# New order of the Mamba input-projection items, with matching waits on the shared scratch tile, and pacing of the MLP weight loads on the Pool queue

A Trainium2 kernel in raw Bass, reviewed for correctness before it was run.

## The reference

~~~python
import numpy as np
import jax
import jax.numpy as jnp
def _softmax(x, axis=-1):
    return jax.nn.softmax(x, axis=axis)
def _gelu(x):
    return jax.nn.gelu(x, approximate=True)
def _silu(x):
    return jax.nn.silu(x)
def _sigmoid(x):
    return jax.nn.sigmoid(x)
def _layernorm(x, axis=-1, eps=1e-05):
    m = jnp.mean(x, axis=axis, keepdims=True)
    v = jnp.var(x, axis=axis, keepdims=True)
    return (x - m) / jnp.sqrt(v + eps)
def _scatter_add(tgt, idx, src, axis=0):
    return tgt.at[idx].add(src)
def _segment_sum(src, seg, n):
    return jax.ops.segment_sum(src, seg, n)
kernel_name = 'mk_macaron_d1_jaxref_r8_ea59f0'
def setup_inputs(seed: int=0):
    np.random.seed(seed)
    _w = jnp.asarray
    def _L0_attn_setup():
        import jax, jax.numpy as jnp
        import numpy as np
        D_MODEL = 256
        D_INNER = 512
        D_XB = 128
        D_STATE = 16
        D_CONV = 4
        DT_RANK = 128
        INTER = 1024
        EPS = 1e-05
        H = D_INNER // D_STATE
        XB_HEADS = D_XB // D_STATE
        REP = D_INNER // D_XB
        GROUP = D_INNER // H
        BATCH, SEQ = (2, 128)
        def _rmsnorm(x, w):
            return x * jax.lax.rsqrt(jnp.mean(x * x, axis=-1, keepdims=True) + EPS) * w
        def _repeat_kv(x_heads):
            return jnp.repeat(x_heads, REP, axis=2)
        def _mamba_mixer(h, in_proj_w, conv_w, conv_b, dt_proj_w, dt_proj_b, A_log, D_param, out_proj_w):
            b, L, _ = h.shape
            zxbcdt = jnp.einsum('bld,pd->blp', h, in_proj_w)
            z, x, B, C, dt = jnp.split(zxbcdt, np.cumsum([D_INNER, D_XB, D_XB, D_INNER]), axis=-1)
            dt = jax.nn.softplus(jnp.einsum('blr,dr->bld', dt, dt_proj_w) + dt_proj_b)
            A = -jnp.exp(A_log)
            x = _repeat_kv(x.reshape(b, L, XB_HEADS, D_STATE)).reshape(b, L, D_INNER)
            Bh = _repeat_kv(B.reshape(b, L, XB_HEADS, D_STATE))
            Ch = C.reshape(b, L, H, D_STATE)
            xc = jax.lax.conv_general_dilated(x.transpose(0, 2, 1), conv_w, window_strides=(1,), padding=[(D_CONV - 1, 0)], feature_group_count=D_INNER, dimension_numbers=('NCH', 'OIH', 'NCH'))
            x = jax.nn.silu(xc + conv_b[None, :, None]).transpose(0, 2, 1)
            xT = x.transpose(1, 0, 2)
            dtT = dt.transpose(1, 0, 2)
            BT = Bh.transpose(1, 0, 2, 3)
            CT = Ch.transpose(1, 0, 2, 3)
            def step(hstate, inp):
                xt, dtt, Bt, Ct = inp
                dA = jnp.exp(dtt[..., None] * A)
                dBx = (dtt * xt).reshape(b, H, GROUP)[..., None] * Bt[:, :, None, :]
                hstate = dA * hstate + dBx.reshape(b, D_INNER, D_STATE)
                y = jnp.einsum('bhgn,bhn->bhg', hstate.reshape(b, H, GROUP, D_STATE), Ct)
                return (hstate, y.reshape(b, D_INNER))
            h0 = jnp.zeros((b, D_INNER, D_STATE), x.dtype)
            _, ys = jax.lax.scan(step, h0, (xT, dtT, BT, CT))
            y = ys.transpose(1, 0, 2) + x * D_param
            y = y * jax.nn.silu(z)
            return jnp.einsum('bld,md->blm', y, out_proj_w)
        key = jax.random.key(seed)
        ks = jax.random.split(key, 16)
        s = 0.02
        proj_dim = 2 * D_INNER + 2 * D_XB + DT_RANK
        dt = jnp.exp(jax.random.uniform(ks[0], (D_INNER,)) * (np.log(0.1) - np.log(0.001)) + np.log(0.001))
        dt = jnp.clip(dt, 0.0001)
        inv_dt = dt + jnp.log(-jnp.expm1(-dt))
        A = jnp.tile(jnp.arange(1, D_STATE + 1, dtype=jnp.float32)[None, :], (D_INNER, 1))
        return {'hidden_states': jax.random.normal(ks[1], (BATCH, SEQ, D_MODEL), jnp.float32), 'in_proj_w': jax.random.normal(ks[2], (proj_dim, D_MODEL), jnp.float32) * s, 'conv_w': jax.random.normal(ks[3], (D_INNER, 1, D_CONV), jnp.float32) * s, 'conv_b': jnp.zeros((D_INNER,), jnp.float32), 'dt_proj_w': jax.random.normal(ks[4], (D_INNER, DT_RANK), jnp.float32) * s, 'dt_proj_b': inv_dt, 'A_log': jnp.log(A), 'D_param': jnp.ones((D_INNER,), jnp.float32), 'out_proj_w': jax.random.normal(ks[5], (D_MODEL, D_INNER), jnp.float32) * s, 'ln1_w': jnp.ones((D_MODEL,), jnp.float32), 'ln2_w': jnp.ones((D_MODEL,), jnp.float32), 'gate_w': jax.random.normal(ks[6], (INTER, D_MODEL), jnp.float32) * s, 'up_w': jax.random.normal(ks[7], (INTER, D_MODEL), jnp.float32) * s, 'down_w': jax.random.normal(ks[8], (D_MODEL, INTER), jnp.float32) * s}
    _L0_attn_in = _L0_attn_setup()
    def _L0_ffn_setup():
        import jax, jax.numpy as jnp
        import numpy as np
        HID = 256
        N_EXP = 32
        F_EXP = 96
        TOP_K = 6
        F_SH = 192
        B, S = (1, 128)
        key = jax.random.key(seed)
        ks = jax.random.split(key, 8)
        s = 0.02
        return {'hidden_states': jax.random.normal(ks[0], (B, S, HID), dtype=jnp.float32), 'gate_w': jax.random.normal(ks[1], (HID, N_EXP), dtype=jnp.float32) * s, 'wg': jax.random.normal(ks[2], (N_EXP, HID, F_EXP), dtype=jnp.float32) * s, 'wu': jax.random.normal(ks[3], (N_EXP, HID, F_EXP), dtype=jnp.float32) * s, 'wd': jax.random.normal(ks[4], (N_EXP, F_EXP, HID), dtype=jnp.float32) * s, 'sg': jax.random.normal(ks[5], (HID, F_SH), dtype=jnp.float32) * s, 'su': jax.random.normal(ks[6], (HID, F_SH), dtype=jnp.float32) * s, 'sd': jax.random.normal(ks[7], (F_SH, HID), dtype=jnp.float32) * s}
    _L0_ffn_in = _L0_ffn_setup()
    _d = {'L0_attn_hidden_states': _L0_attn_in['hidden_states'], 'L0_attn_in_proj_w': _L0_attn_in['in_proj_w'], 'L0_attn_conv_w': _L0_attn_in['conv_w'], 'L0_attn_conv_b': _L0_attn_in['conv_b'], 'L0_attn_dt_proj_w': _L0_attn_in['dt_proj_w'], 'L0_attn_dt_proj_b': _L0_attn_in['dt_proj_b'], 'L0_attn_A_log': _L0_attn_in['A_log'], 'L0_attn_D_param': _L0_attn_in['D_param'], 'L0_attn_out_proj_w': _L0_attn_in['out_proj_w'], 'L0_attn_ln1_w': _L0_attn_in['ln1_w'], 'L0_attn_ln2_w': _L0_attn_in['ln2_w'], 'L0_attn_gate_w': _L0_attn_in['gate_w'], 'L0_attn_up_w': _L0_attn_in['up_w'], 'L0_attn_down_w': _L0_attn_in['down_w'], 'L0_ffn_gate_w': _L0_ffn_in['gate_w'], 'L0_ffn_wg': _L0_ffn_in['wg'], 'L0_ffn_wu': _L0_ffn_in['wu'], 'L0_ffn_wd': _L0_ffn_in['wd'], 'L0_ffn_sg': _L0_ffn_in['sg'], 'L0_ffn_su': _L0_ffn_in['su'], 'L0_ffn_sd': _L0_ffn_in['sd']}
    _x0 = _d['L0_attn_hidden_states']
    _d['L0_attn_hidden_states'] = jax.random.normal(jax.random.fold_in(jax.random.key(seed), 1), (8, 256, 256), dtype=_x0.dtype)
    del _x0
    return _d
def reference(L0_attn_hidden_states, L0_attn_in_proj_w, L0_attn_conv_w, L0_attn_conv_b, L0_attn_dt_proj_w, L0_attn_dt_proj_b, L0_attn_A_log, L0_attn_D_param, L0_attn_out_proj_w, L0_attn_ln1_w, L0_attn_ln2_w, L0_attn_gate_w, L0_attn_up_w, L0_attn_down_w, L0_ffn_gate_w, L0_ffn_wg, L0_ffn_wu, L0_ffn_wd, L0_ffn_sg, L0_ffn_su, L0_ffn_sd):
    def _L0_attn_ref(hidden_states, in_proj_w, conv_w, conv_b, dt_proj_w, dt_proj_b, A_log, D_param, out_proj_w, ln1_w, ln2_w, gate_w, up_w, down_w):
        import jax, jax.numpy as jnp
        import numpy as np
        D_MODEL = 256
        D_INNER = 512
        D_XB = 128
        D_STATE = 16
        D_CONV = 4
        DT_RANK = 128
        INTER = 1024
        EPS = 1e-05
        H = D_INNER // D_STATE
        XB_HEADS = D_XB // D_STATE
        REP = D_INNER // D_XB
        GROUP = D_INNER // H
        BATCH, SEQ = (2, 128)
        def _rmsnorm(x, w):
            return x * jax.lax.rsqrt(jnp.mean(x * x, axis=-1, keepdims=True) + EPS) * w
        def _repeat_kv(x_heads):
            return jnp.repeat(x_heads, REP, axis=2)
        def _mamba_mixer(h, in_proj_w, conv_w, conv_b, dt_proj_w, dt_proj_b, A_log, D_param, out_proj_w):
            b, L, _ = h.shape
            zxbcdt = jnp.einsum('bld,pd->blp', h, in_proj_w)
            z, x, B, C, dt = jnp.split(zxbcdt, np.cumsum([D_INNER, D_XB, D_XB, D_INNER]), axis=-1)
            dt = jax.nn.softplus(jnp.einsum('blr,dr->bld', dt, dt_proj_w) + dt_proj_b)
            A = -jnp.exp(A_log)
            x = _repeat_kv(x.reshape(b, L, XB_HEADS, D_STATE)).reshape(b, L, D_INNER)
            Bh = _repeat_kv(B.reshape(b, L, XB_HEADS, D_STATE))
            Ch = C.reshape(b, L, H, D_STATE)
            xc = jax.lax.conv_general_dilated(x.transpose(0, 2, 1), conv_w, window_strides=(1,), padding=[(D_CONV - 1, 0)], feature_group_count=D_INNER, dimension_numbers=('NCH', 'OIH', 'NCH'))
            x = jax.nn.silu(xc + conv_b[None, :, None]).transpose(0, 2, 1)
            xT = x.transpose(1, 0, 2)
            dtT = dt.transpose(1, 0, 2)
            BT = Bh.transpose(1, 0, 2, 3)
            CT = Ch.transpose(1, 0, 2, 3)
            def step(hstate, inp):
                xt, dtt, Bt, Ct = inp
                dA = jnp.exp(dtt[..., None] * A)
                dBx = (dtt * xt).reshape(b, H, GROUP)[..., None] * Bt[:, :, None, :]
                hstate = dA * hstate + dBx.reshape(b, D_INNER, D_STATE)
                y = jnp.einsum('bhgn,bhn->bhg', hstate.reshape(b, H, GROUP, D_STATE), Ct)
                return (hstate, y.reshape(b, D_INNER))
            h0 = jnp.zeros((b, D_INNER, D_STATE), x.dtype)
            _, ys = jax.lax.scan(step, h0, (xT, dtT, BT, CT))
            y = ys.transpose(1, 0, 2) + x * D_param
            y = y * jax.nn.silu(z)
            return jnp.einsum('bld,md->blm', y, out_proj_w)
        h = _rmsnorm(hidden_states, ln1_w)
        h = hidden_states + _mamba_mixer(h, in_proj_w, conv_w, conv_b, dt_proj_w, dt_proj_b, A_log, D_param, out_proj_w)
        h2 = _rmsnorm(h, ln2_w)
        mlp = jnp.einsum('bli,di->bld', jax.nn.silu(jnp.einsum('bld,id->bli', h2, gate_w)) * jnp.einsum('bld,id->bli', h2, up_w), down_w)
        return h + mlp
    def _L0_ffn_ref(hidden_states, gate_w, wg, wu, wd, sg, su, sd):
        import jax, jax.numpy as jnp
        import numpy as np
        HID = 256
        N_EXP = 32
        F_EXP = 96
        TOP_K = 6
        F_SH = 192
        B, S = (1, 128)
        orig_shape = hidden_states.shape
        x = hidden_states.reshape(-1, HID)
        scores = jax.nn.sigmoid(x @ gate_w)
        topk_w, topk_i = jax.lax.top_k(scores, TOP_K)
        topk_w = topk_w / (jnp.sum(topk_w, axis=-1, keepdims=True) + 1e-20)
        combine = jnp.sum(jax.nn.one_hot(topk_i, N_EXP, dtype=topk_w.dtype) * topk_w[..., None], axis=1)
        g = jnp.einsum('td,edf->tef', x, wg)
        u = jnp.einsum('td,edf->tef', x, wu)
        act = jax.nn.silu(g) * u
        routed = jnp.einsum('tef,efd,te->td', act, wd, combine)
        routed = routed.reshape(orig_shape)
        shared = jax.nn.silu(hidden_states @ sg) * (hidden_states @ su) @ sd
        return routed + shared
    x = L0_attn_hidden_states
    x = x + 0.5 * _L0_ffn_ref(_layernorm(x, axis=-1), L0_ffn_gate_w, L0_ffn_wg, L0_ffn_wu, L0_ffn_wd, L0_ffn_sg, L0_ffn_su, L0_ffn_sd)
    x = x + _L0_attn_ref(_layernorm(x, axis=-1), L0_attn_in_proj_w, L0_attn_conv_w, L0_attn_conv_b, L0_attn_dt_proj_w, L0_attn_dt_proj_b, L0_attn_A_log, L0_attn_D_param, L0_attn_out_proj_w, L0_attn_ln1_w, L0_attn_ln2_w, L0_attn_gate_w, L0_attn_up_w, L0_attn_down_w)
    x = x + 0.5 * _L0_ffn_ref(_layernorm(x, axis=-1), L0_ffn_gate_w, L0_ffn_wg, L0_ffn_wu, L0_ffn_wd, L0_ffn_sg, L0_ffn_su, L0_ffn_sd)
    return x
_drawn_inputs = setup_inputs
def setup_inputs(seed=0):
    import zlib
    import numpy as np
    out = dict(_drawn_inputs(seed))
    spreads = {'L0_attn_conv_b': (0.0, 0.8),
     'L0_attn_D_param': (1.0, 0.6),
     'L0_attn_ln1_w': (1.0, 0.6),
     'L0_attn_ln2_w': (1.0, 0.6)}
    factors = {'L0_attn_in_proj_w': 8.0,
     'L0_attn_conv_w': 8.0,
     'L0_attn_dt_proj_w': 8.0,
     'L0_attn_dt_proj_b': 8.0,
     'L0_attn_A_log': 8.0,
     'L0_attn_out_proj_w': 8.0,
     'L0_attn_gate_w': 3.026,
     'L0_attn_up_w': 2.982,
     'L0_attn_down_w': 2.981,
     'L0_ffn_gate_w': 8.0,
     'L0_ffn_wg': 8.0,
     'L0_ffn_wu': 8.0,
     'L0_ffn_wd': 8.0,
     'L0_ffn_sg': 5.223,
     'L0_ffn_su': 5.125,
     'L0_ffn_sd': 5.141}
    for name, (base, spread) in spreads.items():
        noise = np.random.default_rng([zlib.crc32(name.encode()), seed]).standard_normal(out[name].shape)
        drawn = base * np.exp(spread * noise) if base else spread * noise
        out[name] = jnp.asarray(drawn.astype(out[name].dtype))
    for name, factor in factors.items():
        out[name] = (out[name] * factor).astype(out[name].dtype)
    return out
~~~

## The kernel before

This version passed the check below.

Parts that the change does not touch are left out, as marked.

~~~python
import concourse.bass as bass
from concourse import mybir
from contextlib import ExitStack
P = 128
SEQ, BATCH, DM = 256, 8, 256
KC = DM // P
EXPERTS, FEXP, TOPK, FSH = 32, 96, 6, 192
DI, NST, DXB, RANK, TAPS = 512, 16, 128, 128, 4
JC = DI // P
INTER = 1024
EPS = 1e-5
ROUTED = EXPERTS * FEXP // P
FFN_CHUNKS = ROUTED + -(-FSH // P)
MLP_CHUNKS = INTER // P
PARTS = 3
TT = SEQ // P
PAIRS = NST // 2
UNITS = JC * PAIRS
SCW = EXPERTS + 2
WSLOTS, MSLOTS, HSLOTS = 2, 3, 3
SIDES, GUBS = 2, 3
GROWS = {
    "load": {"x_loaded": 16},
    "store": {"x2_free": 16},
    **{f"mw{i}": {f"mlp_w{i}": 16} for i in range(MSLOTS)},
    "hx": {"x_hi": 1, "x_split": 1},
    "keep": {"kept": 1},
    "ws": {"w_hi": 1, "w_split": 1},
    "g": {"g_filled": 1, "tanh_done": 1},
    "by_g": {"gated": 1},
    "u": {"u_filled": 1},
    "by_u": {"hidden": 1},
    "gum": {"m_filled": 1, "tanh_done": 1, "gated": 1, "hidden": 1},
    "cmb": {"comb_filled": 1},
    "by_comb": {"weighted": 1},
    "down": {"down_done": 1},
    "end": {"residual": KC},
    "r0": {"r_base": 1},
    "n1c": {"side_filled": 1, "centered": 1, "squared": 1},
    "n1r": {"squared": 1},
    "n2c": {"side_filled": 1, "rooted": 1, "rstd": 1, "normed": 1},
    "n2r": {"side_filled": 1, "rooted": 1, "rstd": 1, "normed": KC},
    "rt1": {"side_filled": 1, "rt_exp": 1, "routing": 19},
    "rt2": {"side_filled": 1, "comb_ready": 1},
    "z": {"side_filled": 1, "z_tanh": 1, "z_done": 1},
    "x_first": {"padded": 1, "side_filled": 1, "x_padded": 1, "conv": 2 * TAPS, "x_tanh": 1,
                "x_done": 1},
    "x": {"side_filled": 1, "x_padded": 1, "conv": 2 * TAPS, "x_tanh": 1, "x_done": 1},
    "split": {"side_filled": 1, "part_hi": 2, "part_rest": 1, "part_mid": 1, "part_lo": 1,
              "stacked": 16 * 4 * PARTS},
    "dt": {"side_filled": 1, "dt_pre": 4, "dt_exp": 1},
    "sp": {"dt_ln": 1, "dt_fix": 4, "dtx": 1, "y_init": JC, "decay_zero": 2},
    **{name: {"b_filled": 1, "c_filled": 1, "decay": 2, "driven": 1, "scanned": 1, "read_out": 1,
              "y_sum": sums} for name, sums in (("unit_first", 0), ("unit", 1), ("unit_last", 3))},
    "yz": {"y_gated": 1},
    "outp": {"side_filled": 1, "mixed": 2},
}
STARTS = {"x2_free": 16}
def kind_of(item):
    if item[0] == "n1":
        return "n1r" if item[1] in ("rms1", "rms2") else "n1c"
    if item[0] == "n2":
        return "n2r" if item[1] in ("rms1", "rms2") else "n2c"
    if item[0] in ("mw", "mwn"):
        return f"mw{item[1] % MSLOTS}"
    if item == ("x", 0):
        return "x_first"
    if item[0] == "unit":
        return {0: "unit_first", PAIRS - 1: "unit_last"}.get(item[1] % PAIRS, "unit")
    return item[0]
def items_of(t):
    first, mamba, mlp, second = (0 <= t - lag < BATCH for lag in range(4))
    following = t + 1 < BATCH
    if t < 0:
        return [("load",), ("n1", "ln1"), ("n2", "ln1"), ("rt1", "f1")]
    hand = ([("hx", "f1")] if first else []) + ([("hx", "f2")] if second else [])
    hand += ([("rt2", "f1")] if first else []) + ([("rt2", "f2")] if second else [])
    keep = ([("keep", "f1")] if first else []) + ([("keep", "f2")] if second else [])
    keep += [("load",)] if following else []
    norms = [("n1", "lnA"), ("n2", "lnA"), ("n1", "rms1"), ("n2", "rms1")] if mamba else []
    project = ([("split", 0), ("split", 1), ("split", 2), ("x", 0), ("x", 1), ("z", 0), ("z", 1),
                ("dt", 0), ("dt", 1), ("sp",)] if mamba else [])
    units = [("unit", u) for u in range(UNITS)] if mamba else []
    last = [("yz",), ("outp",), ("n1", "rms2"), ("n2", "rms2")] if mamba else []
    r0 = [("r0",)] if mamba else []
    ln2 = [("n1", "ln2"), ("n2", "ln2"), ("rt1", "f2")] if mlp else []
    ln1 = [("n1", "ln1"), ("n2", "ln1"), ("rt1", "f1")] if following else []
    scan = spread(units, ln2 + ln1) if units else ln2 + ln1
    ahead = [("mwn", c) for c in range(MSLOTS)] if 0 <= t + 1 - 2 < BATCH else []
    ff = ffn_items(first, second)
    near = len(ff) - 16
    light = r0 + scan + last
    early = hand + keep + norms + project
    if mlp:
        heavy = mlp_items()
        lead = spread(heavy[:-2], early) + heavy[-2:] + ahead
    else:
        lead, light = hand + keep + ahead, norms + project + light
    return lead + ahead_of(ff[:near], light) + ff[near:]
def ahead_of(heavy, light):
    return spread(heavy, light) if len(heavy) >= len(light) else spread(light, heavy)
def mlp_items():
    out = []
    for p in range(MLP_CHUNKS + 2):
        if p < MLP_CHUNKS:
            out.append(("gum", "mlp", p))
        if p >= 2:
            out.append(("down", "mlp", p - 2))
            if p - 2 + MSLOTS < MLP_CHUNKS:
                out.append(("mw", p - 2 + MSLOTS))
    return out + [("end", "mlp")]
def ffn_items(first, second):
    if not (first or second):
        return []
    out = [("ws", c) for c in range(WSLOTS)]
    for p in range(FFN_CHUNKS + 2):
# ... lines 117 to 133 left out
USES = {
    "side": {"n1c": [("centered", 1)], "n2c": [("rooted", 1)],
             "n2r": [("rooted", 1)], "rt1": [("rt_exp", 1)], "rt2": [("comb_ready", 1)],
             "z": [("z_done", 1)], "x": [("x_padded", 1)],
             "x_first": [("x_padded", 1)], "split": [("part_rest", 1)],
             "dt": [("dt_pre", 4)], **{name: [("driven", 1), ("read_out", 1)] for name in ("unit_first", "unit", "unit_last")},
             "outp": [("mixed", 2)]},
    "gub": {"g": [("gated", 1)], "u": [("hidden", 1)], "gum": [("hidden", 1)]},
}
ENDED_BY = {"g": "by_g", "u": "by_u"}
BANKS = {"side": SIDES, "gub": GUBS}
class Ledger:
    def __init__(self, steps, turns, loop_at):
        self.steps, self.loop_at = steps, loop_at
        self.before, self.base = [], []
        self.uses = {pool: [] for pool in USES}
        self.use_base = {pool: [] for pool in USES}
        total, uses = dict(STARTS), dict.fromkeys(USES, 0)
        for n, items in enumerate(steps):
            self.base.append(dict(total))
            local, at, mine = {}, {}, {pool: [] for pool in USES}
            for it in items:
                assert it not in at, it
                at[it] = dict(local)
                for s, k in GROWS[kind_of(it)].items():
                    local[s] = local.get(s, 0) + k
                for pool, table in USES.items():
                    for w, (s, k) in enumerate(table.get(kind_of(it), [])):
                        mine[pool].append((it, w, s, k))
            self.before.append(at)
            times = turns if n == loop_at else 1
            for pool in USES:
                self.uses[pool].append(mine[pool])
                self.use_base[pool].append(uses[pool])
                uses[pool] += len(mine[pool]) * times
                assert n != loop_at or len(mine[pool]) % BANKS[pool] == 0, (pool, len(mine[pool]))
            if n == loop_at:
                self.per_turn = dict(local)
# ... lines 172 to 174 left out
def macaron_kernel(nc, d):
    F32, F32R, BF16 = mybir.dt.float32, mybir.dt.float32r, mybir.dt.bfloat16
    ALU, ACT, AX = mybir.AluOpType, mybir.ActivationFunctionType, mybir.AxisListType
    times = [-1, 0, 1, 2, 3] + list(range(BATCH - 1, BATCH + 3))
    steps = [items_of(t) for t in times]
    LOOP = times.index(3)
    TURNS = BATCH - 1 - 3
# ... lines 182 to 184 left out
    with ctx:
        def sb(name, shape, dt=F32):
            return ctx.enter_context(nc.sbuf_tensor(name, shape, dt))
        def bank(name):
            return ctx.enter_context(nc.psum_tensor(name, [P, 512], F32))
# ... lines 190 to 192 left out
        PROJ = 2 * DI + DI + DXB + RANK
# ... lines 194 to 216 left out
        x_lo = sb("x_lo", [P, KC, 2 * SEQ], F32R)
        xn_mlp = sb("xn_mlp", [P, KC, SEQ])
        comb = sb("comb", [PARTS * EXPERTS, 2 * SEQ], BF16)
        wr = [sb(f"wr{i}", [P, 2, 2, KC, P], F32R) for i in range(WSLOTS)]
        wm = [sb(f"wm{i}", [P, 2 * KC + KC, P]) for i in range(MSLOTS)]
        sq = sb("sq", [P, KC, SEQ])
        rstd = sb("rstd", [P, SEQ])
        hid = [sb(f"hid{i}", [P, 2 * SEQ]) for i in range(HSLOTS)]
        z2 = sb("z2", [P, JC, SEQ])
        xs = sb("xs", [P, JC, SEQ])
        dts = sb("dts", [P, JC, SEQ])
        dtx = sb("dtx", [P, JC, SEQ])
        y = xs
        rn = dts[:, 0:KC, :]
        tmp = sb("tmp", [P, 2, SEQ])
        bst = sb("bst", [PARTS * 32, JC, SEQ], BF16)
        cst = sb("cst", [PARTS * 32, 4, JC, SEQ], BF16)
        ring = sb("ring", [P, 4, 2, SEQ])
        ubuf = ring[:, :, :, :].rearrange("p a b s -> p (a b) s")[:, 0:JC, :]
        lbuf = ring[:, :, :, :].rearrange("p a b s -> p (a b) s")[:, JC:2 * JC, :]
        dtr = ring[:, 3, 1, :]
        ysum = ring[:, 3, :, :]
        xpad = ring[:, :, :, :].rearrange("p a b s -> p (a b s)")[
            :, 0:2 * (SEQ + TAPS - 1)].rearrange("p (h s) -> p h s", h=2)
        decays = sb("decays", [P, 2, 2, SEQ])
        decay = [decays[:, i, :, :] for i in range(2)]
        parts = decays[:, :, :, :].rearrange("p a h s -> p (a h s)").bitcast(BF16)[
            :, 0:PARTS * 2 * SEQ].rearrange("p (a h s) -> p a h s", a=PARTS, h=2)
        sc = sb("sc", [P, TT, SCW])
        rep = sb("rep", [P, TT, SCW])
        top8 = sb("top8", [P, TT, 8])
        e_sc = sb("e_sc", [P, TT, EXPERTS])
        cm = sb("cm", [P, TT, EXPERTS])
        pace = sb("pace", [P, 1])
        csum = sb("csum", [P, TT])
        c3 = {call: sb(f"c3_{call}", [P, TT, PARTS * EXPERTS], BF16) for call in ("f1", "f2")}
        gub = [bank(f"gub{i}") for i in range(GUBS)]
        cmb = bank("cmb")
        acc = [bank(f"acc{i}") for i in range(KC)]
        side = [bank(f"side{i}") for i in range(SIDES)]
        names = sorted({s for g in GROWS.values() for s in g})
        sem = {s: ctx.enter_context(nc.semaphore(s)) for s in names}
        consts = ctx.enter_context(nc.semaphore("consts"))
        w_small = ctx.enter_context(nc.semaphore("w_small"))
        w_mamba = ctx.enter_context(nc.semaphore("w_mamba"))
        w_ffn = [ctx.enter_context(nc.semaphore(f"w_ffn{i}")) for i in range(4)]
        a_exp = ctx.enter_context(nc.semaphore("a_exp"))
        a_ready = ctx.enter_context(nc.semaphore("a_ready"))
        zeroed = ctx.enter_context(nc.semaphore("zeroed"))
        SLICES = [(0, 2), (2, 8), (8, 16), (16, FFN_CHUNKS)]
        block = ctx.enter_context(nc.Block())
        class Step:
            def __init__(self, eng, n, turn):
                self.eng, self.n, self.turn = eng, n, turn
                self.at = led.before[n]
            def t(self):
                return times[self.n] if self.turn is None else self.turn + times[self.n]
            def value(self, s, v):
                if self.turn is None:
                    return v if v > 0 else None
                assert v > 0, s
                return self.turn * led.per_turn.get(s, 0) + v
            def count(self, s, item, k, back=0):
                return self.value(s, led.base[self.n].get(s, 0) + self.at[item].get(s, 0) + k - back)
            def prior(self, s):
                v = led.base[self.n].get(s, 0)
                return self.value(s, v) if v else None
            def use(self, pool, item, w=0):
                mine = led.uses[pool][self.n]
                return led.use_base[pool][self.n] + next(
                    i for i, u in enumerate(mine) if u[0] == item and u[1] == w)
            def side_of(self, item, w=0):
                return side[self.use("side", item, w) % SIDES]
            def gub_of(self, item):
                return gub[self.use("gub", item) % GUBS]
            def last_use(self, pool, item, w=0):
                mine, back = led.uses[pool][self.n], BANKS[pool]
                local = self.use(pool, item, w) - led.use_base[pool][self.n]
                if local >= back:
                    it, _, s, k = mine[local - back]
                    it = (ENDED_BY.get(it[0], it[0]),) + it[1:]
                    return s, self.count(s, it, k)
                n = self.n - 1
                while n >= 0 and len(led.uses[pool][n]) < back:
                    n -= 1
                if n < 0:
                    return None
                s = led.uses[pool][n][local - back][2]
                assert self.n != LOOP or s == mine[local - back][2]
                return s, self.prior(s)
# ... lines 307 to 321 left out
        @block.sync
        def _(sp):
            for name, t in (("mean_w", mean_w), ("ident", ident), ("sel_e", sel_e),
                            ("sel_b", sel_b), ("sel_c", sel_c)):
                sp.dma_start(t[:], d[name]).then_inc(consts, 16)
            for name, t in (("w_router", w_router), ("vecs", vecs), ("lnw", lnw), ("a_log", a_neg)):
                sp.dma_start(t[:], d[name]).then_inc(w_small, 16)
            def ffn_slice(i):
                lo, hi = SLICES[i]
                sp.dma_start(w_gu[:, lo:hi], d["w_gu"][:, lo:hi]).then_inc(w_ffn[i], 16)
                sp.dma_start(w_down[:, lo:hi, :], d["w_down"][:, lo:hi, :]).then_inc(w_ffn[i], 16)
            def do(s, it):
                if it[0] == "load":
                    if s.n > 0:
                        sp.wait_ge(sem["kept"], s.count("kept", ("keep", "f1"), 1))
                    sp.dma_start(xin[:], d["x"][s.t() + 1]).then_inc(sem["x_loaded"], 16)
                    if s.n == 0:
                        for i in range(4):
                            ffn_slice(i)
                        for name, t in (("w_in", w_in), ("w_dt", w_dt), ("w_out", w_out)):
                            sp.dma_start(t[:], d[name]).then_inc(w_mamba, 16)
                if it[0] == "split":
                    if it[1] == 0:
                        if (least := s.prior("c_filled")) is not None:
                            sp.wait_ge(sem["c_filled"], least)
                    sp.wait_ge(sem["part_lo"], s.count("part_lo", it, 1))
                    for q in range(4):
                        for a in range(PARTS):
# ... lines 350 to 353 left out
                            else:
                                j = 2 * (it[1] - 1)
                                dst = cst[rows, q, j:j + 2, :]
                            sp.dma_start(dst, src).then_inc(sem["stacked"], 16)
                if it[0] == "store":
                    sp.wait_ge(sem["residual"], s.count("residual", ("end", "f2"), KC))
                    sp.dma_start(d["out"][s.t() - 3], x2kept[:]).then_inc(sem["x2_free"], 16)
            walk(sp, do)
            sp.wait_ge(sem["x2_free"], STARTS["x2_free"] + 16 * BATCH)
        @block.tensor
        def _(pe):
# ... lines 365 to 379 left out
            def do(s, it):
# ... lines 381 to 395 left out
                elif kind == "gum":
                    c = it[2]
                    if c == 0:
                        pe.wait_ge(sem["normed"], s.prior("normed"))
                    landed = f"mlp_w{c % MSLOTS}"
                    if c < MSLOTS:
                        pe.wait_ge(sem[landed], s.prior(landed))
                    else:
                        pe.wait_ge(sem[landed], s.count(landed, ("mw", c), 16))
                    if (over := s.last_use("gub", it)) is not None:
                        pe.wait_ge(sem[over[0]], over[1])
                    b, w = s.gub_of(it), wm[c % MSLOTS]
                    for half in range(2):
                        for k in range(KC):
# ... lines 410 to 423 left out
                elif kind == "down":
# ... lines 425 to 435 left out
                    for k in range(KC):
                        w = wm[c % MSLOTS][:, 2 * KC + k, :] if mlp else w_down[:, c, k * P:(k + 1) * P]
                        last = mm(acc[k][:, a:b], w, h[:, a:b], start=(c == 0),
                                  stop=(c == (MLP_CHUNKS if mlp else FFN_CHUNKS) - 1))
# ... lines 440 to 475 left out
                elif kind == "rt2":
# ... lines 477 to 483 left out
                    last.then_inc(sem["side_filled"], 1)
                elif kind in ("z", "x", "split"):
                    if kind == "split" and it[1] == 0:
                        pe.wait_ge(sem["normed"], s.count("normed", ("n2", "rms1"), KC))
                        if first_mamba[0]:
# ... lines 489 to 493 left out
                    at = {"z": 2 * it[1] * P, "x": DI + 2 * it[1] * P,
                          "split": 2 * DI + 2 * it[1] * P}[kind]
                    for h in range(2):
                        for k in range(KC):
# ... lines 498 to 500 left out
                    last.then_inc(sem["side_filled"], 1)
                elif kind == "dt":
                    pe.wait_ge(sem["part_hi"], s.count("part_hi", ("split", 0), 2))
                    if (over := s.last_use("side", it)) is not None:
                        pe.wait_ge(sem[over[0]], over[1])
# ... lines 506 to 511 left out
                elif kind == "unit":
                    u = it[1]
                    j, p = u // PAIRS, u % PAIRS
                    if u == 0:
                        pe.wait_ge(sem["stacked"], s.count("stacked", ("split", 2), 16 * 4 * PARTS))
                    if (over := s.last_use("side", it, 0)) is not None:
                        pe.wait_ge(sem[over[0]], over[1])
# ... lines 519 to 544 left out
        def _(act):
            A = nc.scalar.activation
# ... lines 547 to 549 left out
            def do(s, it):
# ... lines 551 to 571 left out
                      scale=0.5).then_inc(sem["tanh_done"], 1)
                elif kind == "n1":
                    src = {"ln1": xc["f1"], "ln2": xc["f2"]}.get(it[1], hn)
                    if kind_of(it) == "n1c":
                        act.wait_ge(sem["centered"], s.count("centered", it, 1))
                    elif it[1] == "rms1":
                        act.wait_ge(sem["normed"], s.count("normed", ("n2", "lnA"), 1))
                    else:
                        act.wait_ge(sem["mixed"], s.count("mixed", ("outp",), 1))
                    A(sq[:], src[:], ACT.Square).then_inc(sem["squared"], 1)
                elif kind == "n2":
                    act.wait_ge(sem["side_filled"], s.count("side_filled", it, 1))
                    A(rstd[:], s.side_of(it)[:, 0:SEQ], ACT.Sqrt,
                      bias=eps_col[:, 0:1]).then_inc(sem["rooted"], 1)
                elif kind == "rt1":
                    act.wait_ge(sem["side_filled"], s.count("side_filled", it, 1))
                    A(e_sc[:], s.side_of(it)[:, 0:TT * EXPERTS].rearrange("p (a e) -> p a e", a=TT),
                      ACT.Exp, scale=-1.0).then_inc(sem["rt_exp"], 1)
                elif kind == "z":
                    act.wait_ge(sem["side_filled"], s.count("side_filled", it, 1))
                    j = 2 * it[1]
                    if j == 0:
                        if (least := s.prior("y_gated")) is not None:
                            act.wait_ge(sem["y_gated"], least)
                    A(z2[:, j:j + 2, :], pair(s.side_of(it)), ACT.Tanh,
                      scale=0.5).then_inc(sem["z_tanh"], 1)
                elif kind == "x":
                    act.wait_ge(sem["side_filled"], s.count("side_filled", it, 1))
                    if it[1] == 0 and (least := s.prior("y_sum")) is not None:
                        act.wait_ge(sem["y_sum"], least)
                    if (least := s.count("conv", it, 0)) is not None:
                        act.wait_ge(sem["conv"], least)
                    A(xpad[:, :, TAPS - 1:], pair(s.side_of(it)), ACT.Copy).then_inc(sem["x_padded"], 1)
                    act.wait_ge(sem["conv"], s.count("conv", it, 2 * TAPS))
                    act.wait_ge(sem["part_lo"], s.count("part_lo", ("split", 2), 1))
                    if (least := s.count("x_done", it, 0)) is not None:
                        act.wait_ge(sem["x_done"], least)
                    A(tmp[:], xs[:, 2 * it[1]:2 * it[1] + 2, :], ACT.Tanh).then_inc(sem["x_tanh"], 1)
                elif kind == "split":
                    act.wait_ge(sem["side_filled"], s.count("side_filled", it, 1))
                    if it[1] == 0 and (least := s.prior("scanned")) is not None:
                        act.wait_ge(sem["scanned"], least)
                    if (least := s.count("stacked", it, 0)) is not None:
                        act.wait_ge(sem["stacked"], least)
                    b = pair(s.side_of(it))
                    if it[1] == 0:
                        A(dtr, b[:, 1, :], ACT.Copy).then_inc(sem["part_hi"], 1)
                        A(parts[:, 0, 0, :], b[:, 0, :], ACT.Copy).then_inc(sem["part_hi"], 1)
                        act.wait_ge(sem["part_rest"], s.count("part_rest", it, 1))
                        A(parts[:, 1, 0, :], tmp[:, 0, :], ACT.Copy).then_inc(sem["part_mid"], 1)
                    else:
                        for h in range(2):
                            A(parts[:, 0, h, :], b[:, h, :], ACT.Copy).then_inc(sem["part_hi"], 1)
                        act.wait_ge(sem["part_rest"], s.count("part_rest", it, 1))
                        A(parts[:, 1, :, :], tmp[:], ACT.Copy).then_inc(sem["part_mid"], 1)
                elif kind == "dt":
                    act.wait_ge(sem["side_filled"], s.count("side_filled", it, 1))
                    if it[1] == 0:
                        act.wait_ge(sem["conv"], s.count("conv", ("x", 1), 2 * TAPS))
                        if (least := s.prior("y_sum")) is not None:
                            act.wait_ge(sem["y_sum"], least)
                        if (least := s.prior("decay")) is not None:
                            act.wait_ge(sem["decay"], least)
                    b = pair(s.side_of(it))
                    for h in range(2):
                        j = 2 * it[1] + h
                        A(ubuf[:, j, :], b[:, h, :], ACT.Abs, bias=vecs[:, j, 1:2]).then_inc(sem["dt_pre"], 1)
                        A(dts[:, j, :], b[:, h, :], ACT.Relu, bias=vecs[:, j, 1:2]).then_inc(sem["dt_pre"], 1)
                    act.wait_ge(sem["dt_pre"], s.count("dt_pre", it, 4))
                    u = ubuf[:, 2 * it[1]:2 * it[1] + 2, :]
                    A(u, u, ACT.Exp, scale=-1.0).then_inc(sem["dt_exp"], 1)
                elif kind == "sp":
                    act.wait_ge(sem["dt_exp"], s.count("dt_exp", ("dt", 1), 1))
                    A(lbuf, ubuf, ACT.Ln, bias=1.0).then_inc(sem["dt_ln"], 1)
                elif kind == "unit":
                    u = it[1]
                    j, p = u // PAIRS, u % PAIRS
                    if u == 0:
                        act.wait_ge(sem["dt_fix"], s.count("dt_fix", ("sp",), 4))
                        if s.n == 2:
                            act.wait_ge(a_ready, 1)
                    if u < 2:
                        act.wait_ge(sem["stacked"], s.count("stacked", ("split", 2), 16 * 4 * PARTS))
                        act.wait_ge(sem["decay_zero"], s.count("decay_zero", ("sp",), 2))
                    if (least := s.count("scanned", it, 1, back=2)) is not None:
                        act.wait_ge(sem["scanned"], least)
# ... lines 658 to 663 left out
        def _(dve):
# ... lines 665 to 675 left out
            def do(s, it):
# ... lines 677 to 758 left out
                elif kind == "z":
                    j = 2 * it[1]
                    dve.wait_ge(sem["z_tanh"], s.count("z_tanh", it, 1))
                    v.scalar_tensor_tensor(z2[:, j:j + 2, :], z2[:, j:j + 2, :], 1.0, pair(s.side_of(it)),
                                           ALU.add, ALU.mult).then_inc(sem["z_done"], 1)
                elif kind == "x":
                    if it[1] == 0:
                        if (least := s.prior("y_sum")) is not None:
                            dve.wait_ge(sem["y_sum"], least)
                        v.memset(xpad[:, :, 0:TAPS - 1], 0.0).then_inc(sem["padded"], 1)
                        dve.wait_ge(sem["padded"], s.count("padded", it, 1))
                    dve.wait_ge(sem["x_padded"], s.count("x_padded", it, 1))
                    if it[1] == 0:
                        if (least := s.prior("y_init")) is not None:
                            dve.wait_ge(sem["y_init"], least)
                    for k in range(TAPS):
                        for h in range(2):
                            j = 2 * it[1] + h
                            o, i = xs[:, j, :], xpad[:, h, k:k + SEQ]
                            w = vecs[:, j, 3 + k:4 + k]
                            if k == 0:
                                v.tensor_scalar(o, i, w, vecs[:, j, 2:3], ALU.mult,
                                                ALU.add).then_inc(sem["conv"], 1)
                            else:
                                dve.wait_ge(sem["conv"], s.count("conv", it, 2 * k + h - 1))
                                v.scalar_tensor_tensor(o, i, w, o, ALU.mult,
                                                       ALU.add).then_inc(sem["conv"], 1)
                    dve.wait_ge(sem["x_tanh"], s.count("x_tanh", it, 1))
                    o = xs[:, 2 * it[1]:2 * it[1] + 2, :]
                    v.scalar_tensor_tensor(o, tmp[:], 1.0, o, ALU.add, ALU.mult).then_inc(sem["x_done"], 1)
                elif kind == "split":
                    dve.wait_ge(sem["part_hi"], s.count("part_hi", it, 2))
                    b = pair(s.side_of(it))
                    n = 1 if it[1] == 0 else 2
                    v.tensor_tensor(tmp[:, 0:n, :], b[:, 0:n, :], parts[:, 0, 0:n, :],
                                    ALU.subtract).then_inc(sem["part_rest"], 1)
                    dve.wait_ge(sem["part_mid"], s.count("part_mid", it, 1))
                    v.tensor_tensor(parts[:, 2, 0:n, :], tmp[:, 0:n, :], parts[:, 1, 0:n, :],
                                    ALU.subtract).then_inc(sem["part_lo"], 1)
                elif kind == "sp":
                    dve.wait_ge(sem["stacked"], s.count("stacked", ("split", 2), 16 * 4 * PARTS))
                    for i in range(2):
                        v.memset(decay[i][:, :, 0:1], 0.0).then_inc(sem["decay_zero"], 1)
                    dve.wait_ge(sem["dt_exp"], s.count("dt_exp", ("dt", 1), 1))
                    if (least := s.prior("driven")) is not None:
                        dve.wait_ge(sem["driven"], least)
                    v.tensor_scalar(dtx[:], ubuf, 1.0, -1.0, ALU.add, ALU.add).then_inc(sem["dt_fix"], 1)
                    dve.wait_ge(sem["dt_fix"], s.count("dt_fix", it, 1))
                    v.tensor_tensor(dtx[:], ubuf, dtx[:], ALU.subtract).then_inc(sem["dt_fix"], 1)
                    dve.wait_ge(sem["dt_fix"], s.count("dt_fix", it, 2))
                    dve.wait_ge(sem["dt_ln"], s.count("dt_ln", it, 1))
                    v.tensor_tensor(dtx[:], dtx[:], lbuf, ALU.add).then_inc(sem["dt_fix"], 1)
                    dve.wait_ge(sem["dt_fix"], s.count("dt_fix", it, 3))
                    v.tensor_tensor(dts[:], dtx[:], dts[:], ALU.add).then_inc(sem["dt_fix"], 1)
                    dve.wait_ge(sem["dt_fix"], s.count("dt_fix", it, 4))
                    dve.wait_ge(sem["x_done"], s.count("x_done", ("x", 1), 1))
                    v.tensor_tensor(dtx[:], dts[:], xs[:], ALU.mult).then_inc(sem["dtx"], 1)
                    dve.wait_ge(sem["dtx"], s.count("dtx", it, 1))
                    for j in range(JC):
                        v.tensor_scalar(y[:, j, :], xs[:, j, :], vecs[:, j, 0:1], None,
                                        ALU.mult).then_inc(sem["y_init"], 1)
                elif kind == "unit":
                    u = it[1]
                    j = u // PAIRS
                    w = ring[:, u % 3, :, :]
                    if u == 0:
                        dve.wait_ge(sem["dtx"], s.count("dtx", ("sp",), 1))
                    if u >= 3:
                        by = u - 3 if (u - 3) % PAIRS else u - 2
# ... lines 828 to 849 left out
            def route(s, it):
# ... lines 851 to 869 left out
                    link(v.match_replace(rep[:, tt, :], top8[:, tt, :], sc[:, tt, :], 0.0))
                settle()
                link(v.tensor_tensor(cm[:], sc[:, :, 0:EXPERTS], rep[:, :, 0:EXPERTS], ALU.subtract))
                settle()
                link(v.tensor_reduce(csum[:], cm[:], axis=AX.X, op=ALU.add))
                settle()
                link(v.tensor_scalar(csum[:], csum[:], 1e-20, None, ALU.add))
                settle()
                link(v.reciprocal(csum[:], csum[:]))
                settle()
                for tt in range(TT):
                    link(v.tensor_scalar(cm[:, tt, :], cm[:, tt, :], csum[:, tt:tt + 1], None, ALU.mult))
                settle()
                E = EXPERTS
                out = c3[it[1]]
                link(v.tensor_copy(out[:, :, 0:E], cm[:]))
                settle()
                link(v.tensor_tensor(cm[:], cm[:], out[:, :, 0:E], ALU.subtract))
                settle()
                link(v.tensor_copy(out[:, :, E:2 * E], cm[:]))
                settle()
                link(v.tensor_tensor(out[:, :, 2 * E:3 * E], cm[:], out[:, :, E:2 * E], ALU.subtract))
                assert done[0] == 19
            walk(dve, do)
        @block.gpsimd
        def _(pool):
            def do(s, it):
                if it[0] in ("mw", "mwn"):
                    c = it[1]
                    if it[0] == "mw":
                        pool.wait_ge(sem["down_done"], s.count("down_done", ("down", "mlp", c - MSLOTS), 1))
                    elif ("end", "mlp") in s.at:
                        used = ("down", "mlp", MLP_CHUNKS - 1)
                        pool.wait_ge(sem["down_done"], s.count("down_done", used, 1))
                    pool.dma_start(wm[c % MSLOTS][:], d["w_mlp"][c]).then_inc(
                        sem[f"mlp_w{c % MSLOTS}"], 16)
                if it[0] == "ws":
                    w = wr[it[1] % WSLOTS]
                    pool.wait_ge(sem["w_hi"], s.count("w_hi", it, 1))
                    nc.gpsimd.tensor_tensor(w[:, 1], w_gu[:, it[1]], w[:, 0].bitcast(F32),
                                            ALU.subtract).then_inc(sem["w_split"], 1)
                if it[0] == "unit" and it[1] % PAIRS:
                    u = it[1]
                    j, p = u // PAIRS, u % PAIRS
                    TT_ = nc.gpsimd.tensor_tensor
                    pool.wait_ge(sem["read_out"], s.count("read_out", it, 1))
                    if p == 1:
                        if j:
                            pool.wait_ge(sem["y_sum"], s.count("y_sum", it, 0))
                        TT_(ysum, ring[:, (u - 1) % 3], ring[:, u % 3], ALU.add).then_inc(sem["y_sum"], 1)
                    else:
                        pool.wait_ge(sem["y_sum"], s.count("y_sum", it, 0))
                        TT_(ysum, ysum, ring[:, u % 3], ALU.add).then_inc(sem["y_sum"], 1)
                    if p == PAIRS - 1:
                        pool.wait_ge(sem["y_sum"], s.count("y_sum", it, 1))
                        TT_(ysum[:, 0], ysum[:, 0], ysum[:, 1], ALU.add).then_inc(sem["y_sum"], 1)
                        if j == 0:
                            pool.wait_ge(sem["y_init"], s.count("y_init", ("sp",), JC))
                        pool.wait_ge(sem["y_sum"], s.count("y_sum", it, 2))
                        TT_(y[:, j], y[:, j], ysum[:, 0], ALU.add).then_inc(sem["y_sum"], 1)
            walk(pool, do)
def kernel(**inputs):
    import numpy as np
    import concourse.bacc as bacc
    from concourse import mybir as _m
    from concourse.bass_utils import run_bass_kernel_spmd as run
    import ml_dtypes
    g = {k.removeprefix("L0_"): np.asarray(v) for k, v in inputs.items()}
    c = np.ascontiguousarray
# ... lines 939 to 987 left out
    d = {k: nc.dram_tensor(f"in_{k}", v.shape, _m.dt.from_np(v.dtype), kind="ExternalInput").ap()
         for k, v in arrays.items()}
    d["out"] = nc.dram_tensor("out", xt.shape, _m.dt.float32, kind="ExternalOutput").ap()
# ... lines 991 to 995 left out
~~~

## The change

The change interleaves the B/dt/C split items with the x items, and places the second gate projection after the two dt items. PE, ACT and DVE then alternate between independent pieces of the projection instead of queueing behind one kind. The shared `tmp` tile gets per-item ordering: each `x` waits for the `part_lo` of its own split, and each split waits for every earlier `x_done`. The MLP weight loads are each preceded by a tiny Pool memset, counted by `mw_free`, that paces the queue.

~~~diff
--- before.py
+++ after.py
@@ -21,9 +21,9 @@
 SIDES, GUBS = 2, 3
 GROWS = {
     "load": {"x_loaded": 16},
     "store": {"x2_free": 16},
-    **{f"mw{i}": {f"mlp_w{i}": 16} for i in range(MSLOTS)},
+    **{f"mw{i}": {"mw_free": 1, f"mlp_w{i}": 16} for i in range(MSLOTS)},
     "hx": {"x_hi": 1, "x_split": 1},
     "keep": {"kept": 1},
     "ws": {"w_hi": 1, "w_split": 1},
     "g": {"g_filled": 1, "tanh_done": 1},
@@ -77,10 +77,10 @@
     hand += ([("rt2", "f1")] if first else []) + ([("rt2", "f2")] if second else [])
     keep = ([("keep", "f1")] if first else []) + ([("keep", "f2")] if second else [])
     keep += [("load",)] if following else []
     norms = [("n1", "lnA"), ("n2", "lnA"), ("n1", "rms1"), ("n2", "rms1")] if mamba else []
-    project = ([("split", 0), ("split", 1), ("split", 2), ("x", 0), ("x", 1), ("z", 0), ("z", 1),
-                ("dt", 0), ("dt", 1), ("sp",)] if mamba else [])
+    project = ([("split", 0), ("x", 0), ("split", 1), ("x", 1), ("split", 2), ("z", 0),
+                ("dt", 0), ("dt", 1), ("z", 1), ("sp",)] if mamba else [])
     units = [("unit", u) for u in range(UNITS)] if mamba else []
     last = [("yz",), ("outp",), ("n1", "rms2"), ("n2", "rms2")] if mamba else []
     r0 = [("r0",)] if mamba else []
     ln2 = [("n1", "ln2"), ("n2", "ln2"), ("rt1", "f2")] if mlp else []
@@ -247,8 +247,9 @@
         top8 = sb("top8", [P, TT, 8])
         e_sc = sb("e_sc", [P, TT, EXPERTS])
         cm = sb("cm", [P, TT, EXPERTS])
         pace = sb("pace", [P, 1])
+        pool_pace = sb("pool_pace", [P, 1])
         csum = sb("csum", [P, TT])
         c3 = {call: sb(f"c3_{call}", [P, TT, PARTS * EXPERTS], BF16) for call in ("f1", "f2")}
         gub = [bank(f"gub{i}") for i in range(GUBS)]
         cmb = bank("cmb")
@@ -602,9 +603,9 @@
                     if (least := s.count("conv", it, 0)) is not None:
                         act.wait_ge(sem["conv"], least)
                     A(xpad[:, :, TAPS - 1:], pair(s.side_of(it)), ACT.Copy).then_inc(sem["x_padded"], 1)
                     act.wait_ge(sem["conv"], s.count("conv", it, 2 * TAPS))
-                    act.wait_ge(sem["part_lo"], s.count("part_lo", ("split", 2), 1))
+                    act.wait_ge(sem["part_lo"], s.count("part_lo", ("split", it[1]), 1))
                     if (least := s.count("x_done", it, 0)) is not None:
                         act.wait_ge(sem["x_done"], least)
                     A(tmp[:], xs[:, 2 * it[1]:2 * it[1] + 2, :], ACT.Tanh).then_inc(sem["x_tanh"], 1)
                 elif kind == "split":
@@ -789,8 +790,10 @@
                 elif kind == "split":
                     dve.wait_ge(sem["part_hi"], s.count("part_hi", it, 2))
                     b = pair(s.side_of(it))
                     n = 1 if it[1] == 0 else 2
+                    if (least := s.count("x_done", it, 0)) is not None:
+                        dve.wait_ge(sem["x_done"], least)
                     v.tensor_tensor(tmp[:, 0:n, :], b[:, 0:n, :], parts[:, 0, 0:n, :],
                                     ALU.subtract).then_inc(sem["part_rest"], 1)
                     dve.wait_ge(sem["part_mid"], s.count("part_mid", it, 1))
                     v.tensor_tensor(parts[:, 2, 0:n, :], tmp[:, 0:n, :], parts[:, 1, 0:n, :],
@@ -900,8 +903,11 @@
                         pool.wait_ge(sem["down_done"], s.count("down_done", ("down", "mlp", c - MSLOTS), 1))
                     elif ("end", "mlp") in s.at:
                         used = ("down", "mlp", MLP_CHUNKS - 1)
                         pool.wait_ge(sem["down_done"], s.count("down_done", used, 1))
+                    if (least := s.count("mw_free", it, 0)) is not None:
+                        pool.wait_ge(sem["mw_free"], least)
+                    nc.gpsimd.memset(pool_pace[:], 0.0).then_inc(sem["mw_free"], 1)
                     pool.dma_start(wm[c % MSLOTS][:], d["w_mlp"][c]).then_inc(
                         sem[f"mlp_w{c % MSLOTS}"], 16)
                 if it[0] == "ws":
                     w = wr[it[1] % WSLOTS]
~~~

## The check

The check is the build for the chip, then a run in the instruction-level simulator with its race detector on. The run must end, and the outputs must be finite and agree with the reference within bounds. The ways it can end:

A. it passes
B. a data race: two accesses to the same memory (SBUF, PSUM or DRAM) that nothing orders, a PSUM bank conflict among them
C. a semaphore race: a wait that different increments can meet, or an increment or clear that is not ordered with a wait and can change what the wait sees
D. deadlock or hang: instructions wait on each other for ever, whether the build finds the cycle, the simulator stops, or the run times out
E. NaN or inf turns up in an output or on the way
F. wrong values: finite, but they differ from the reference by more than the check allows
G. a read of memory that was never written or still holds another tile's data, or an access out of bounds
H. the build refuses the kernel: no space, an operand or instruction that the hardware rules do not allow, or a check of the builder such as low-precision accumulation
I. the chip stops the program with an error

## The review, before the run

Each engine walks the same item list, so the new order is `split0, x0, split1, x1, split2, z0, dt0, dt1, z1, sp` on PE, ACT, DVE and SP alike.

**`tmp`.**
- DVE writes it in `split`, and ACT reads it for `part_mid`. ACT overwrites it with Tanh in `x`, and DVE reads that for `x_done`.
- `x0` and `x1` wait for `part_lo` of `("split", it[1])`, the split just before them.
- `split1` and `split2` wait for all earlier `x_done`. In the first Mamba step `split0` gets count 0, hence None. In the loop the base is 4, so the assert on `v > 0` holds. Safe.

**Side banks (`SIDES` = 2).** The use two back is:
- `x0`: the `rooted` of rms1
- `split1`: `part_rest` of `split0`
- `x1`: `x_padded` of `x0`
- `split2`: `part_rest` of `split1`
- `z0`: `x_padded` of `x1`
- `dt0`: `part_rest` of `split2`
- `dt1`: `z_done` of `z0`
- `z1`: `dt_pre` (4) of `dt0`

Each of these is the last read of its bank. The number of uses is unchanged, so the parity assert holds. No bank conflict.

**`parts`, `bst`, `cst`.** ACT still waits for all earlier `stacked` before it rewrites `parts`. The DVE write of `parts[:, 2]` follows `part_hi`. Safe.

**`ring` aliases.**
- `xpad` covers `ring[:, 0]` plus six elements, and `dtr` is `ring[:, 3, 1]`, so `x0` between `split0` and `dt` does not touch `dtr`.
- `ubuf` overlaps `xpad`, but `dt0` waits for the `conv` of `("x", 1)`.
- `lbuf` is written after `dt_exp` of `dt1`, hence after PE read `dtr`. Safe.

**`mw_free`.** There is one increment per `mw` or `mwn`, 8 per loop turn, and the base is 3 + 8 = 11 at the loop. The first item has count 0 and no wait. Only Pool increments it. `pool_pace` is ordered with itself. Safe.

**Deadlock.** `z1` on PE needs `dt_pre` of `dt0`. ACT gives that after `side_filled` of `dt0`, which precedes `z1`. No cycle.

**`dts` and `rn`: least trust.** `rn = dts[:, 0:KC, :]` with KC = 2, so `rn` is chunks 0 and 1 of `dts`.
- The matmul operand of the `z`/`x`/`split` branch lies in omitted lines. That branch waits for `normed` of `("n2", "rms1")`. `hn` is that norm's source, and `xn_mlp` must stay live for the overlapping MLP. `rn` has exactly the needed shape, so it is almost certainly the projection input.
- The alias is sound only if every projection has read `rn` before `dt0`. The old order ended with `z1` and then `dt0`, and `side_filled` of `dt0` covered all the earlier matmuls.
- Now `dt0` runs `A(dts[:, j, :], b[:, h, :], ACT.Relu, ...)` for j = 0 and 1, exactly over `rn`, and `z1` reads `rn` afterwards.

This is not a race. The bank reuse makes `z1` on PE wait for all four `dt_pre` of `dt0`, so both Relu writes have finished. `dt1` writes chunks 2 and 3, which are disjoint from `rn`. The DVE write of `dts` in `sp` comes after `z1` on DVE, which waits for `z_tanh` and so for the matmul. Everything is ordered, in the wrong order.

`z1` therefore projects relu(dt + bias) in place of the normed hidden state. The dt bias is about −18 to −55 after its factor of 8, against a projected spread of roughly 5, so the Relu output is mostly zero. Gate channels 256 to 511 become about 0, and silu of them does too. Half of the gated `y` disappears before `outp`, in every batch. Values stay finite. With `out_proj_w` scaled by 8 the Mamba branch is comparable to the rest of the output, so no reasonable bound hides this.

Space: four more bytes per partition and one more semaphore, harmless.

Chances: A 7, B 6, C 1, D 2, E 1, F 81, G 1, H 1, I 0.

Forecast: F.

## The result

The version gave wrong values.

~~~text
output 0 (8, 256, 256): relative error 5.833e-01 (under 2e-2 is asked for); farthest at (6, 84, 143): 4.373356342315674 for -2145.357666015625
~~~

## The repair

A later version passed the same check. Against the failing version:

~~~diff
--- before.py
+++ after.py
@@ -72,20 +72,20 @@
     first, mamba, mlp, second = (0 <= t - lag < BATCH for lag in range(4))
     following = t + 1 < BATCH
     if t < 0:
         return [("load",), ("n1", "ln1"), ("n2", "ln1"), ("rt1", "f1")]
     hand = ([("hx", "f1")] if first else []) + ([("hx", "f2")] if second else [])
     hand += ([("rt2", "f1")] if first else []) + ([("rt2", "f2")] if second else [])
     keep = ([("keep", "f1")] if first else []) + ([("keep", "f2")] if second else [])
     keep += [("load",)] if following else []
     norms = [("n1", "lnA"), ("n2", "lnA"), ("n1", "rms1"), ("n2", "rms1")] if mamba else []
-    project = ([("split", 0), ("x", 0), ("split", 1), ("x", 1), ("split", 2), ("z", 0),
-                ("dt", 0), ("dt", 1), ("z", 1), ("sp",)] if mamba else [])
+    project = ([("split", 0), ("x", 0), ("split", 1), ("x", 1), ("split", 2), ("z", 0), ("z", 1),
+                ("dt", 0), ("dt", 1), ("sp",)] if mamba else [])
     units = [("unit", u) for u in range(UNITS)] if mamba else []
     last = [("yz",), ("outp",), ("n1", "rms2"), ("n2", "rms2")] if mamba else []
     r0 = [("r0",)] if mamba else []
     ln2 = [("n1", "ln2"), ("n2", "ln2"), ("rt1", "f2")] if mlp else []
     ln1 = [("n1", "ln1"), ("n2", "ln1"), ("rt1", "f1")] if following else []
     scan = spread(units, ln2 + ln1) if units else ln2 + ln1
     ahead = [("mwn", c) for c in range(MSLOTS)] if 0 <= t + 1 - 2 < BATCH else []
     ff = ffn_items(first, second)
     near = len(ff) - 16
@@ -900,19 +900,19 @@
                 if it[0] in ("mw", "mwn"):
                     c = it[1]
                     if it[0] == "mw":
                         pool.wait_ge(sem["down_done"], s.count("down_done", ("down", "mlp", c - MSLOTS), 1))
                     elif ("end", "mlp") in s.at:
                         used = ("down", "mlp", MLP_CHUNKS - 1)
                         pool.wait_ge(sem["down_done"], s.count("down_done", used, 1))
                     if (least := s.count("mw_free", it, 0)) is not None:
                         pool.wait_ge(sem["mw_free"], least)
-                    nc.gpsimd.memset(pool_pace[:], 0.0).then_inc(sem["mw_free"], 1)
+                    nc.gpsimd.tensor_tensor(pool_pace[:], eps_col[:], eps_col[:], ALU.add).then_inc(sem["mw_free"], 1)
                     pool.dma_start(wm[c % MSLOTS][:], d["w_mlp"][c]).then_inc(
                         sem[f"mlp_w{c % MSLOTS}"], 16)
                 if it[0] == "ws":
                     w = wr[it[1] % WSLOTS]
                     pool.wait_ge(sem["w_hi"], s.count("w_hi", it, 1))
                     nc.gpsimd.tensor_tensor(w[:, 1], w_gu[:, it[1]], w[:, 0].bitcast(F32),
                                             ALU.subtract).then_inc(sem["w_split"], 1)
                 if it[0] == "unit" and it[1] % PAIRS:
                     u = it[1]
~~~

## Which parts matter

Each of these was run through the same check:

- only the part of the repair at lines 81 to 82 (from `project = ([("split", 0), ("x", 0), ("split", 1), ("x", 1), ("split", `) of the failing version: passed the check
- only the part of the repair at lines 909 to 909 (from `nc.gpsimd.memset(pool_pace[:], 0.0).then_inc(sem["mw_free"], 1)`) of the failing version: gave wrong values, as before

## Why

The fault is the place of `("z", 1)` in `project`. The failing version puts it after `("dt", 0)` and `("dt", 1)`. The buffer that breaks is declared far away: `rn = dts[:, 0:KC, :]`, with `KC` = 2. So `rn` is chunks 0 and 1 of the tile that the `dt` items fill.

The order of events in a step with Mamba work is as follows.

1. The rms1 norm ends, and `split`, `x` and `z0` project from the normed state.
2. PE runs `dt0` and raises `side_filled`.
3. ACT runs `A(dts[:, j, :], b[:, h, :], ACT.Relu, bias=vecs[:, j, 1:2])` for j = 0 and 1, which replaces all of `rn`.
4. PE runs `z1`. Its side bank was last used by `dt0`, whose entry in `USES` is `("dt_pre", 4)`. PE therefore waits for both Relu writes before it reads.

`z1` thus multiplies its weights by relu(dt + bias). The accesses are ordered by a semaphore, so the race detector has nothing to report. The values are finite, so the first failure is the comparison.

On size, `dt_proj_b` lies between about -18 and -55 after its factor of 8. The Relu output is then mostly zero, and the gate for channels 256 to 511 is close to zero. Half of the gated `y` goes missing. That fits a relative error of 5.833e-01, although the printed numbers do not prove this figure.

The operand of the projection matmuls lies in omitted lines, as does the bank wait of that branch, so the read of `rn` and the wait are inferred. The inference of `rn` is tight. Of the projection's own writes, moving `z1` behind `dt0` and `dt1` puts before it only those to side banks, `ubuf` and `dts`. The bank reuse is covered by waits, and `ubuf` belongs to `ring`, where no view shown is the normed state. `rn` has exactly the shape [P, KC, SEQ] of the projection input.

The part at lines 81 to 82 decides. Alone it passed the check. It puts `("z", 1)` back before `("dt", 0)` and leaves the split and x items interleaved. All readers of `rn` then precede `dt0` on PE, and ACT writes `dts` only after `side_filled` of `dt0`. The Trainium skill, "TensorE: Matmul & The Clock Gate", states that matmuls start and complete in program order, so that one wait covers the earlier reads. This is a cure: the overwritten operand is no longer read.

The part at line 909, which replaces the Pool memset by a `tensor_tensor` on `eps_col`, gave wrong values as before when taken alone. It has nothing to do with the fault. Why it was made is not settled.

The new waits on `tmp` (`part_lo` of the item's own split, and `x_done` in DVE's split) stay in the passing versions, as does `mw_free`. They are not at fault.

An order with `z1` between `dt0` and `dt1` was not run. By the code it would be wrong too, since `dt0` alone covers `rn`, but as a race: the side bank two uses back from `z1` would then be that of `z0`, so `z1` would wait for `z_done` and not for `dt_pre` of `dt0`, and its read of `rn` would not be ordered with the Relu writes. Giving `rn` its own tile and keeping the failing order would remove the overwrite too, but the kernel's tiles already fill nearly all of SBUF, so the 2,048 bytes per partition of such a tile would first have to be freed elsewhere; this was also not run.

## On a chip

Yes: the code itself orders `z1` after the Relu writes into the same bytes, so a chip would compute the same wrong gate and report no error. This rests on the kernel's code; no chip run is shown.

## The review in hindsight

The forecast was right, and the cause it named is the one that the isolated repair confirms.

The deciding step was to place `rn = dts[:, 0:KC, :]` beside the new order and ask whether every reader of `rn` still came before `dt0`. The second step, counting side banks to find that `z1` waits for `dt_pre` of `dt0`, separated wrong values from a race. Without it, B would have looked as likely as F.

The projection operand was in omitted lines, and the review marked it as an inference ("almost certainly"), which was fair. It could have been made tighter by listing everything that `dt0` and `dt1` write and noting that only `dts` can hold the projection's input.

The closing of the `tmp`, `parts`, `xpad` and `mw_free` suspicions also held: all of that code stays in the version that passed with lines 81 to 82 alone. No real flaw shows.

## What to carry to other kernels

When a change reorders work items, list every alias of every buffer that a moved item, or an item it changes places with, reads or writes, and check that the last reader of the old contents still comes before the first writer of the new and that a wait orders the two. In-order queues and bank-reuse waits can make a wrong order fully synchronised, so a clean race detector says nothing about which value is read. An alias declared far from the item list, such as a view of a tile that is written later, is where the old order was carrying an unwritten rule.
